# A change to a kernel

A Trainium2 kernel in raw Bass. Each change is traced through the code before it is run; then its result is given, and at the end why.

## The inputs

From the reference program:

~~~python
kernel_name = 'mk_flamingo_gated_d4_seqx_r8_9e8736'
~~~

The reference program's inputs, by name, type and shape:

~~~text
x: float32 [16, 64, 128]
ctx_1024: float32 [16, 64, 128]
itok_BxS_8_8191: int32 [16, 64]
itok_BxS2_1_8191: int32 [16, 64]
mask_BxSxS2_if1: int32 [16, 64, 64]
mask_BxS2_bk0: bool [16, 64]
g_xattn: float32 [4]
g_ffn: float32 [4]
L0_xattn_W: float32 [128, 256]
L0_xattn_b: float32 [128]
L0_ffn_Wq: float32 [128, 256]
L0_ffn_bq: float32 [256]
L0_ffn_bn_gamma: float32 [32]
L0_ffn_bn_beta: float32 [32]
L0_ffn_sub_key0: float32 [32, 16]
L0_ffn_sub_key1: float32 [32, 16]
L0_ffn_expert_down: float32 [128, 128]
L0_ffn_expert_up: float32 [128, 128]
L1_xattn_W_q: float32 [128, 128]
L1_xattn_W_k: float32 [128, 128]
L1_xattn_W_v: float32 [128, 128]
L1_xattn_W_o: float32 [128, 128]
L1_ffn_rW1: float32 [64, 128]
L1_ffn_rb1: float32 [64]
L1_ffn_ln_g: float32 [64]
L1_ffn_ln_b: float32 [64]
L1_ffn_rW2: float32 [8, 64]
L1_ffn_rb2: float32 [8]
L1_ffn_qW: float32 [8, 128, 128]
L1_ffn_qb: float32 [8, 128]
L1_ffn_kW: float32 [8, 128, 128]
L1_ffn_kb: float32 [8, 128]
L1_ffn_vW: float32 [8, 128, 128]
L1_ffn_vb: float32 [8, 128]
L1_ffn_oW: float32 [8, 128, 128]
L1_ffn_ob: float32 [8, 128]
L2_xattn_Wq: float32 [128, 128]
L2_xattn_Wk: float32 [128, 128]
L2_xattn_Wv: float32 [128, 128]
L2_xattn_Wo: float32 [128, 128]
L2_ffn_gate_w: float32 [16, 128]
L2_ffn_w1: float32 [16, 64, 128]
L2_ffn_w3: float32 [16, 64, 128]
L2_ffn_w2: float32 [16, 128, 64]
L2_ffn_sw1: float32 [64, 128]
L2_ffn_sw3: float32 [64, 128]
L2_ffn_sw2: float32 [128, 64]
L3_xattn_ln_x_g: float32 [128]
L3_xattn_ln_x_b: float32 [128]
L3_xattn_ln_l_g: float32 [128]
L3_xattn_ln_l_b: float32 [128]
L3_xattn_q_gamma: float32 [64]
L3_xattn_k_gamma: float32 [64]
L3_xattn_W_q: float32 [128, 128]
L3_xattn_W_kv: float32 [128, 256]
L3_xattn_W_out: float32 [128, 128]
L3_xattn_b_out: float32 [128]
L3_ffn_fast_b: float32 [16, 16]
L3_ffn_w_fc: float32 [512, 128]
L3_ffn_w_proj: float32 [128, 512]
L3_ffn_u: float32 [512, 16]
L3_ffn_v: float32 [16, 128]
L3_ffn_gate: float32 []
~~~

## The kernel

This version passes the check below. Parts that the changes do not touch are left out, as marked.

~~~python
from contextlib import ExitStack
import numpy as np
import concourse.bass as bass
from concourse import mybir
F32 = mybir.dt.float32
I32 = mybir.dt.int32
ACT = mybir.ActivationFunctionType
ALU = mybir.AluOpType
AX = mybir.AxisListType
P = 128
BATCH, SEQ, DIM = 16, 64, 128
TOKENS = BATCH * SEQ
TILES = TOKENS // P
HEADS, HEAD_DIM = 16, 8
HALF = 512
PK_HEADS, PK_KEYS, PK_TOP = 8, 32, 4
PK_EXPERTS = 128
PK_GROUPS = 2 * PK_HEADS
PK_FAR = PK_EXPERTS // PK_KEYS
AE, AE_HID = 8, 64
FE, FE_HID, FE_TOP = 16, 64, 4
PAIRS = FE // 2 + 1
L_HEADS, L_DIM = 2, 64
KEYS = 2 * SEQ
HIDDEN, RANK = 512, 16
CHUNKS = HIDDEN // P
EPS = 1e-5
MASKED = -1e30
SCALE8 = float(HEAD_DIM ** -0.5)
V_COLS = 32
RING_K, RING_Q, RING_V = 4, 8, 5
PAIRS_H = HEADS // 2
POOL_HEADS = 12
PACK = [
    ("ident", P), ("w1t", P), ("w2t", P), ("ones", P),
    ("rows", 5 * P),
    ("pk_wq", 2 * P), ("pk_bq", 2), ("pk_gamma", 1), ("pk_beta", 1), ("pk_keys", 2 * P),
    ("pk_group", 8), ("pk_mean", P), ("pk_down", P), ("pk_up", P),
    ("a1_q", P), ("a1_k", P), ("a1_v", P), ("a1_o", P), ("head_rows", HEADS),
# ... lines 40 to 53 left out
PACK_COLS = _at
GROUPS = ["rows", "pk_up", "head_rows", "e_ob", "e_o", "sink", "f_w2", "b_gate"]
def group_ends():
    return [OFFSET[name][0] + OFFSET[name][1] for name in GROUPS]
def build(nc, d_x, d_ctx, d_ctxt, d_pack, d_gates, d_qpos, d_kpos, d_mask, d_keep, d_out, layers=8):
    ctx = ExitStack()
    with ctx:
        def sb(name, cols, dt=F32):
            return ctx.enter_context(nc.sbuf_tensor(name, [P, cols], dt))
        def sem(name):
            return ctx.enter_context(nc.semaphore(name))
        bank = [ctx.enter_context(nc.psum_tensor(f"bank{i}", [P, HALF], F32)) for i in range(8)]
        pack = sb("pack", PACK_COLS)
        def W(name, a=0, n=None, rows=P):
            at, width = OFFSET[name]
            return pack[0:rows, at + a:at + a + (width if n is None else n)]
        X = sb("X", TOKENS)
        H = sb("H", TOKENS)
        HT = sb("HT", TOKENS)
        CT = sb("ctxT", TOKENS)
        KBD = sb("KBD", RING_K * 2 * HEADS * SEQ)
        SCR = sb("scratch", 16384)
        VM = sb("VM", RING_V * 2 * PAIRS_H * V_COLS)
        QT = sb("QT", RING_Q * P)
        KT = sb("KT", RING_Q * P)
        PB = sb("probs", 2 * HEADS * SEQ)
        PTB = sb("probsT", 2 * HEADS * SEQ)
        OTB = sb("heads_outT", 2 * P)
# ... lines 82 to 86 left out
        rstd = sb("rstd", TILES)
        neghalf = sb("neghalf", 2 * P)
        rowmax = sb("rowmax", HEADS)
        rsum = sb("rsum", 2 * HEADS)
# ... lines 91 to 95 left out
        ND = QT[:, 0:TILES * SEQ]
        MADD = QT[:, TILES * SEQ:2 * TILES * SEQ]
        small = sb("small", 512)
        GATES = sb("expert_gates", TILES * AE)
        GT = H[0:AE, :]
        OB = sb("out_bias", P)
# ... lines 102 to 106 left out
        MV = mv[:, :].rearrange("p (t c) -> p t c", c=2)
        STATS = stats[:, :].rearrange("p (t c) -> p t c", c=6)
# ... lines 109 to 127 left out
        class Order:
            def __init__(self, eng, name):
                self.eng, self.sem, self.n = eng, own[name], 0
            def mark(self, ins):
                ins.then_inc(self.sem, 1)
                self.n += 1
            def settle(self):
                self.eng.wait_ge(self.sem, self.n)
            def link(self, ins):
                self.mark(ins)
                self.settle()
        def end_layer(eng, k):
            eng.drain().then_inc(layer_end, 1)
            eng.wait_ge(layer_end, 5 * (k + 1))
        first_use = {0: (0,), 1: (1,), 2: (2,), 3: (3, 4), 4: (5,), 5: (6,), 6: (7,)}
        def norm_vector(v, order, src, dst, n):
            for t in range(TILES):
                order.mark(v.bn_stats(STATS[:, t, :], src(t)))
            order.settle()
            for t in range(TILES):
                last = v.bn_aggr(MV[:, t, :], STATS[:, t, :])
            last.then_inc(var_ready, 1)
            v.wait_ge(rstd_ready, n + 1)
            for t in range(TILES):
                v.tensor_scalar(dst(t), src(t), MV[:, t, 0:1], rstd[:, t:t + 1], ALU.subtract, ALU.mult)\
                    .then_inc(normed, 1)
        def norm_pool(g, order, n):
            g.wait_ge(var_ready, n + 1)
            order.link(g.tensor_scalar(var_eps[:, :], MV[:, :, 1], EPS, None, ALU.add))
            g.tensor_tensor(rstd[:, :], var_eps[:, :], neghalf[:, 0:TILES], ALU.pow).then_inc(rstd_ready, 1)
        def turn_tensor(pe, src, norm_n, banks=(0, 1)):
            for t in range(TILES):
                pe.wait_ge(normed, TILES * norm_n + t + 1)
                ins = pe.transpose(bank[banks[t // 4]][:, P * (t % 4):P * (t % 4) + P], src(t), ident)
                if t % 4 == 3:
                    ins.then_inc(turned, 1)
        def turn_scalar(a, n, banks=(0, 1)):
            for j in range(2):
                a.wait_ge(turned, 2 * n + j + 1)
                a.copy(HT[:, HALF * j:HALF * j + HALF], bank[banks[j]][:, :]).then_inc(ht_ready, 1)
        def x_tile(t):
            return Xt[:, t, :]
        def h_tile(t):
            return Ht[:, t, :]
        def ht(t, n=1):
            return HT[:, P * t:P * (t + n)]
        def add_to_x(v, k, half, src):
            xs = X[:, HALF * half:HALF * half + HALF]
            return v.scalar_tensor_tensor(xs, src, gate[:, k:k + 1], xs, ALU.mult, ALU.add)
        CS = small[:, 0:BATCH]
        CSB = SCR[:, 0:TOKENS]
        def l0x_vector(v, o):
            v.wait_ge(in_ctx, 16)
            o.link(v.tensor_reduce(CS, CT[:, :].rearrange("p (b s) -> p b s", b=BATCH), AX.X, ALU.add))
            v.tensor_scalar(CSB.rearrange("p (b s) -> p b s", b=BATCH),
                            CS[:, :, None].to_broadcast([P, BATCH, SEQ]), 1.0 / SEQ, None, ALU.mult)\
                .then_inc(ctx_mean, 1)
            v.wait_ge(in_x, 16)
            norm_vector(v, o, x_tile, h_tile, 0)
            v.wait_ge(gate_ready, 1)
            for j in range(2):
                v.wait_ge(l0_out, j + 1)
                add_to_x(v, 0, j, bank[2 + j][:, :])
        def l0x_tensor(pe):
            pe.wait_ge(in_pack[0], 16)
            turn_tensor(pe, h_tile, 0)
            pe.wait_ge(ctx_mean, 1)
            for t in range(TILES):
                pe.wait_ge(ht_ready, t // 4 + 1)
                out = bank[2 + t // 4][:, P * (t % 4):P * (t % 4) + P]
                pe.matmul(out, ht(t), W("w1t"), start=True, stop=False)
                pe.matmul(out, CSB[:, P * t:P * t + P], W("w2t"), start=False, stop=False)
                ins = pe.matmul(out, W("ones", rows=1), W("rows", row_at["b0"], P, rows=1), start=False, stop=True)
                if t % 4 == 3:
                    ins.then_inc(l0_out, 1)
        qa = SCR[:, 0:2048].rearrange("p (a t) -> p a t", a=2)
        qn = SCR[:, 2048:4096].rearrange("p (a t) -> p a t", a=2)
        sq = SCR[:, 4096:6144].rearrange("p (a t) -> p a t", a=2)
        sc = SCR[:, 6144:10240].rearrange("p (t g k) -> p t g k", t=TILES, g=PK_GROUPS)
        mk = SCR[:, 10240:14336].rearrange("p (t g k) -> p t g k", t=TILES, g=PK_GROUPS)
        pw = SCR[:, 14336:16384].rearrange("p (b h i k) -> p b h i k", b=2, h=PK_HEADS, i=PK_FAR)
        gelu_t = SCR[:, 0:1024]
        wg = SCR[:, 2048:3072]
        wexp = SCR[:, 3072:4096].rearrange("p (t e) -> p t e", t=TILES)
        keybd = SCR[:, 14336:14592]
        keysq = SCR[:, 14592:14848]
        pkst = small[:, 0:64]
        n2 = small[:, 64:192]
        rn = small[:, 192:320]
        top8 = small[:, 320:448]
        totals = small[:, 448:464]
        rtot = small[:, 464:480]
        rem = small[:, 480:488]
        near = small[:, 488:496]
        farw = small[:, 496:497]
        p0n = PTB[:, 0:TILES * PK_HEADS * PK_FAR]
        p0nt = p0n[:, :].rearrange("p (t h i) -> p t h i", t=TILES, h=PK_HEADS)
        knorm = PTB[:, 512:512 + 2 * P]
        pk_q, pk_qa = sem("pk_q"), sem("pk_qa")
        pk_keysq, pk_keysum, pk_keyn2, pk_keyr = sem("pk_keysq"), sem("pk_keysum"), sem("pk_keyn2"), sem("pk_keyr")
        pk_keyready = sem("pk_keyready")
        pk_rowstat, pk_stat, pk_qvar, pk_qrstd = sem("pk_rowstat"), sem("pk_stat"), sem("pk_qvar"), sem("pk_qrstd")
        pk_qn, pk_sq, pk_score, pk_norm2 = sem("pk_qn"), sem("pk_sq"), sem("pk_score"), sem("pk_norm2")
        pk_n2, pk_rn, pk_sc, pk_exp = sem("pk_n2"), sem("pk_rn"), sem("pk_sc"), sem("pk_exp")
        pk_p0, pk_pw, pk_w, pk_wt, pk_wg = sem("pk_p0"), sem("pk_pw"), sem("pk_w"), sem("pk_wt"), sem("pk_wg")
        pk_eh, pk_gelu, pk_out, pk_pwread = sem("pk_eh"), sem("pk_gelu"), sem("pk_out"), sem("pk_pwread")
        pk_scread = sem("pk_scread")
        def l0f_keys_vector(v, o):
            v.tensor_tensor(keysq, W("pk_keys"), W("pk_keys"), ALU.mult).then_inc(pk_keysq, 1)
            v.wait_ge(pk_keysum, 1)
            v.tensor_scalar(knorm[:, :], bank[2][:, 0:2 * P], 1e-24, None, ALU.max).then_inc(pk_keyn2, 1)
            v.wait_ge(pk_keyr, 1)
            v.tensor_tensor(keybd, W("pk_keys"), knorm[:, :], ALU.mult).then_inc(pk_keyready, 1)
        def l0f_vector(v, o):
            norm_vector(v, o, x_tile, h_tile, 1)
            l0f_keys_vector(v, o)
            st = pkst[:, 0:24].rearrange("p (a c) -> p a c", a=4)
            agg = pkst[:, 24:28].rearrange("p (a c) -> p a c", a=2)
            for a_ in range(2):
                for j in range(2):
                    v.wait_ge(pk_qa, 2 * a_ + j + 1)
                    o.mark(v.bn_stats(st[:, 2 * a_ + j, :], qa[:, a_, HALF * j:HALF * j + HALF]))
            o.settle()
            for a_ in range(2):
                o.mark(v.bn_aggr(agg[:, a_, :], st[:, 2 * a_:2 * a_ + 2, :].rearrange("p a c -> p (a c)")))
            o.settle()
            msq = pkst[:, 28:30]
            o.link(v.tensor_tensor(msq, agg[:, :, 0], agg[:, :, 0], ALU.mult))
            v.tensor_tensor(agg[:, :, 1], agg[:, :, 1], msq, ALU.add).then_inc(pk_rowstat, 1)
            v.wait_ge(pk_stat, 1)
            stat = pkst[:, 30:32]
            o.link(v.tensor_copy(stat, bank[2][:, 0:2]))
            mean2, qvar = pkst[:, 32:33], pkst[:, 33:34]
            o.link(v.tensor_tensor(mean2, stat[:, 0:1], stat[:, 0:1], ALU.mult))
            o.link(v.tensor_tensor(qvar, stat[:, 1:2], mean2, ALU.subtract))
            v.tensor_scalar(pkst[:, 34:35], qvar, EPS, None, ALU.add).then_inc(pk_qvar, 1)
            v.wait_ge(pk_qrstd, 1)
            scale, shift = pkst[:, 36:37], pkst[:, 37:38]
            o.link(v.tensor_tensor(scale, pkst[:, 35:36], W("pk_gamma"), ALU.mult))
            o.link(v.tensor_tensor(pkst[:, 38:39], stat[:, 0:1], scale, ALU.mult))
            o.link(v.tensor_tensor(shift, W("pk_beta"), pkst[:, 38:39], ALU.subtract))
            for a_ in range(2):
                v.tensor_scalar(qn[:, a_, :], qa[:, a_, :], scale, shift, ALU.mult, ALU.add).then_inc(pk_qn, 1)
            v.wait_ge(pk_norm2, 1)
            v.tensor_scalar(n2, bank[3][:, 0:P], 1e-24, None, ALU.max).then_inc(pk_n2, 1)
            v.wait_ge(pk_rn, 1)
            rng = rn.rearrange("p (t g) -> p t g", t=TILES)
            for t in range(TILES):
                v.wait_ge(pk_score, t + 1)
                v.tensor_tensor(sc[:, t], bank[4 + t % 4][:, :].rearrange("p (g k) -> p g k", g=PK_GROUPS),
                                rng[:, t, :, None].to_broadcast([P, PK_GROUPS, PK_KEYS]), ALU.mult)\
                    .then_inc(pk_sc, 1)
                v.wait_ge(pk_sc, 2 * t + 1)
                for g_ in range(PK_GROUPS):
                    o.mark(v.max(top8[:, 8 * g_:8 * g_ + 8], sc[:, t, g_, :]))
                o.settle()
                fourth = top8.rearrange("p (g k) -> p g k", g=PK_GROUPS)[:, :, PK_TOP - 1:PK_TOP]
                v.tensor_tensor(mk[:, t], sc[:, t], fourth.to_broadcast([P, PK_GROUPS, PK_KEYS]), ALU.is_ge)\
                    .then_inc(pk_sc, 1)
            hh = "p (h c) k -> p h c k"
            for t in range(TILES):
                v.wait_ge(pk_exp, t + 1)
                o.link(v.tensor_tensor(mk[:, t], mk[:, t], sc[:, t], ALU.mult))
                first = mk[:, t].rearrange(hh, c=2)[:, :, 0, :]
                o.mark(v.tensor_reduce(totals, mk[:, t], AX.X, ALU.add))
                o.mark(v.tensor_reduce(rem, first[:, :, PK_FAR:PK_KEYS], AX.X, ALU.add))
                o.settle()
                o.link(v.reciprocal(rtot, totals))
                rt = rtot.rearrange("p (h c) -> p h c", c=2)
                o.mark(v.tensor_tensor(near, rt[:, :, 0], rt[:, :, 1], ALU.mult))
                o.mark(v.tensor_tensor(rem, rem, rt[:, :, 0], ALU.mult))
                o.settle()
                v.tensor_tensor(p0nt[:, t], first[:, :, 0:PK_FAR],
                                near[:, :, None].to_broadcast([P, PK_HEADS, PK_FAR]), ALU.mult).then_inc(pk_p0, 1)
                o.link(v.tensor_reduce(farw, rem, AX.X, ALU.add))
                v.wait_ge(pk_pw, t + 1)
                v.tensor_reduce(wexp[:, t, :], pw[:, t % 2].rearrange("p h i k -> p (i k) h"), AX.X, ALU.add)\
                    .then_inc(pk_pwread, 1)
                v.wait_ge(pk_pwread, t + 1)
                last = wexp[:, t, PK_EXPERTS - 1:PK_EXPERTS]
                v.tensor_tensor(last, last, farw, ALU.add).then_inc(pk_w, 1)
            for j in range(2):
                v.wait_ge(pk_wt, j + 1)
                v.wait_ge(pk_gelu, j + 1)
                v.tensor_tensor(wg[:, HALF * j:HALF * j + HALF], bank[j][:, :],
                                gelu_t[:, HALF * j:HALF * j + HALF], ALU.mult).then_inc(pk_wg, 1)
            for j in range(2):
                v.wait_ge(pk_out, j + 1)
                add_to_x(v, 1, j, bank[4 + j][:, :])
        def l0f_tensor(pe):
            pe.wait_ge(pk_keysq, 1)
            pe.matmul(bank[2][:, 0:2 * P], W("ones"), keysq, start=True, stop=True).then_inc(pk_keysum, 1)
            for j in range(2):
                for a_ in range(2):
                    pass
            for a_ in range(2):
                for j in range(2):
                    pe.wait_ge(ht_ready, 2 * 1 + j + 1)
                    pe.matmul(bank[4 + 2 * a_ + j][:, :], W("pk_wq", P * a_, P), HT[:, HALF * j:HALF * j + HALF],
                              start=True, stop=True).then_inc(pk_q, 1)
            pe.wait_ge(pk_keyn2, 1)
            pe.wait_ge(pk_rowstat, 1)
            agg = pkst[:, 24:28].rearrange("p (a c) -> p a c", a=2)
            for a_ in range(2):
                ins = pe.matmul(bank[2][:, 0:2], W("pk_mean"), agg[:, a_, :], start=(a_ == 0), stop=(a_ == 1))
            ins.then_inc(pk_stat, 1)
            for a_ in range(2):
                pe.wait_ge(pk_sq, a_ + 1)
            for t in range(TILES):
                for a_ in range(2):
                    ins = pe.matmul(bank[3][:, 16 * t + 8 * a_:16 * t + 8 * a_ + 8], sq[:, a_, P * t:P * t + P],
                                    W("pk_group"), start=True, stop=True)
            ins.then_inc(pk_norm2, 1)
            pe.wait_ge(pk_qa, 4)
            pe.wait_ge(pk_keyready, 1)
            for t in range(TILES):
                if t >= 4:
                    pe.wait_ge(pk_sc, 2 * (t - 4) + 1)
                for a_ in range(2):
                    ins = pe.matmul(bank[4 + t % 4][:, 2 * P * a_:2 * P * a_ + 2 * P], qn[:, a_, P * t:P * t + P],
                                    keybd, start=True, stop=True)
                ins.then_inc(pk_score, 1)
            pe.wait_ge(pk_stat, 1)
            for j in range(2):
                if j == 0:
                    pe.wait_ge(pk_qvar, 1)
                if j == 1:
                    pe.wait_ge(pk_n2, 1)
                pe.matmul(bank[2 + j][:, :], W("pk_down"), HT[:, HALF * j:HALF * j + HALF],
                          start=True, stop=True).then_inc(pk_eh, 1)
            for t in range(TILES):
                pe.wait_ge(pk_w, t + 1)
                ins = pe.transpose(bank[t // 4][:, P * (t % 4):P * (t % 4) + P], wexp[:, t, :], ident)
                if t % 4 == 3:
                    ins.then_inc(pk_wt, 1)
            pe.wait_ge(pk_sc, 2 * TILES)
            for t in range(TILES):
                pe.wait_ge(pk_wg, t // 4 + 1)
                ins = pe.matmul(bank[4 + t // 4][:, P * (t % 4):P * (t % 4) + P], wg[:, P * t:P * t + P], W("pk_up"),
                                start=True, stop=True)
                if t % 4 == 3:
                    ins.then_inc(pk_out, 1)
        def l0f_scalar(a):
            for a_ in range(2):
                for j in range(2):
                    a.wait_ge(pk_q, 2 * a_ + j + 1)
                    a.activation(qa[:, a_, HALF * j:HALF * j + HALF], bank[4 + 2 * a_ + j][:, :], ACT.Identity,
                                 bias=W("pk_bq", a_, 1)).then_inc(pk_qa, 1)
            for a_ in range(2):
                a.wait_ge(pk_qn, a_ + 1)
                a.activation(sq[:, a_, :], qn[:, a_, :], ACT.Square).then_inc(pk_sq, 1)
            position_bias_scalar(a)
            for t in range(TILES):
                a.wait_ge(pk_sc, 2 * t + 2)
                a.activation(sc[:, t], sc[:, t], ACT.Exp).then_inc(pk_exp, 1)
            for j in range(2):
                a.wait_ge(pk_eh, j + 1)
                a.activation(gelu_t[:, HALF * j:HALF * j + HALF], bank[2 + j][:, :], ACT.Gelu).then_inc(pk_gelu, 1)
        def l0f_pool(g, o):
            norm_pool(g, o, 1)
            g.wait_ge(pk_keyn2, 1)
            g.tensor_tensor(knorm[:, :], knorm[:, :], neghalf[:, :], ALU.pow).then_inc(pk_keyr, 1)
            g.wait_ge(pk_qvar, 1)
            g.tensor_tensor(pkst[:, 35:36], pkst[:, 34:35], neghalf[:, 0:1], ALU.pow).then_inc(pk_qrstd, 1)
            g.wait_ge(pk_n2, 1)
            g.tensor_tensor(rn, n2, neghalf[:, 0:P], ALU.pow).then_inc(pk_rn, 1)
            position_bias_pool(g)
            for t in range(TILES):
                g.wait_ge(pk_p0, t + 1)
                if t == 0:
                    g.wait_ge(pk_score, TILES)
                if t >= 2:
                    g.wait_ge(pk_pwread, t - 1)
                second = mk[:, t].rearrange("p (h c) k -> p h c k", c=2)[:, :, 1, :]
                shape = [P, PK_HEADS, PK_FAR, PK_KEYS]
                g.tensor_tensor(pw[:, t % 2], p0nt[:, t][:, :, :, None].to_broadcast(shape),
                                second[:, :, None, :].to_broadcast(shape), ALU.mult).then_inc(pk_pw, 1)
        a_proj, a_q, a_k, a_v = sem("a_proj"), sem("a_q"), sem("a_k"), sem("a_v")
        a_kbd = [sem("a_kbd_pool"), sem("a_kbd_scalar")]
        a_s, a_sub, a_exp = sem("a_s"), sem("a_sub"), sem("a_exp")
        a_t, a_r = sem("a_t"), sem("a_r")
        a_norm = [sem("a_norm_pool"), sem("a_norm_vector")]
        a_sum, a_inv, a_max = sem("a_sum"), sem("a_inv"), sem("a_max")
        a_pt = [sem("a_pt0"), sem("a_pt1")]
        a_pv, a_ots, a_out, a_x = sem("a_pv"), sem("a_ots"), sem("a_out"), sem("a_x")
        a_biased, a_sloped = sem("a_biased"), sem("a_sloped")
        rope_q, rope_k = sem("rope_q"), sem("rope_k")
        lead_s, lead_n, lead_t, lead_pv, lead_out = 2, 3, 4, 5, 6
        class Attention:
            def __init__(self, first, experts, tiles_before, gate_k, wq, wk, wv, wo, self_kv, rope=False, biased=False,
                         keys=None):
                self.first, self.experts, self.n = first, experts, experts * TILES
                self.tiles_before, self.gate_k = tiles_before, gate_k
                self.wq, self.wk, self.wv, self.wo = wq, wk, wv, wo
                self.self_kv, self.rope, self.biased, self.keys = self_kv, rope, biased, keys
        spread_keys = SCR[:, 0:8192].rearrange("p (u b h k) -> p u b h k", u=RING_K, b=2, h=HEADS)
        cross1 = Attention(0, 1, 0, 2, "a1_q", "a1_k", "a1_v", "a1_o", False, biased=True, keys=spread_keys)
        moe = Attention(8, AE, 8, 3, "e_q", "e_k", "e_v", "e_o", True, keys=KBDu)
        cross2 = Attention(8 + 8 * AE, 1, 16, 4, None, None, "a2_v", "a2_o", False, rope=True, keys=KBDu)
        bias1 = KBD[:, :].rearrange("p (t h k) -> p t h k", t=TILES, h=HEADS)
        S_BANK, PT_BANK, O_BANK, PJ_BANK, Y_BANK = (0, 1), (2, 3), 4, (5, 6), 7
        PROJECTED = cross1.n + moe.n
        qb_scaled = sb("qb_scaled", AE)
        def attend_tensor(pe, A):
            for s in range(A.n + lead_out + 1):
                i = s - lead_t
                if 0 <= i < A.n:
                    g = A.first + i
                    for half in range(2):
                        pe.wait_ge(a_norm[half], g + 1)
# ... lines 438 to 444 left out
                if 0 <= i < A.n:
                    g = A.first + i
                    if A.rope:
                        pe.wait_ge(rope_q, 2)
# ... lines 449 to 463 left out
                if 0 <= i < A.n:
                    g = A.first + i
                    pe.wait_ge(a_v, g + 1)
                    for half in range(2):
# ... lines 468 to 470 left out
                    for b in range(2):
                        for j in (0, 2, 4, 6, 1, 3, 5, 7):
                            at = 1024 * (g % 2) + P * j + SEQ * b
                            ins = pe.matmul(bank[O_BANK][V_COLS * (j // 2):V_COLS * (j // 2 + 1), SEQ * b:SEQ * b + SEQ],
                                            VMu[:, g % RING_V, b, j, :], PTB[:, at:at + SEQ],
                                            start=(j % 2 == 0), stop=(j % 2 == 1))
                    ins.then_inc(a_pv, 1)
                i = s
                if i < A.n:
                    g, t, e = A.first + i, i // A.experts, i % A.experts
                    if g > 1:
                        pe.wait_ge(a_v, g - 1)
# ... lines 483 to 495 left out
                if 0 <= i < A.n:
                    g, t, e = A.first + i, i // A.experts, i % A.experts
                    pe.wait_ge(a_ots, g + 1)
                    y = bank[Y_BANK][:, 0:P]
# ... lines 500 to 507 left out
        def attend_scalar(a, A):
            for s in range(A.n + lead_pv + 1):
                i = s - 1
                if 0 <= i < A.n:
                    g, e = A.first + i, i % A.experts
                    a.wait_ge(a_proj, g + 1)
                    pj, q0 = bank[PJ_BANK[g % 2]], P * (g % RING_Q)
# ... lines 515 to 546 left out
                if 0 <= i < A.n:
                    g = A.first + i
                    for half in range(2):
                        a.wait_ge(a_t, 2 * g + half + 1)
                        if g >= 2:
                            a.wait_ge(a_pv, g - 1)
                        at = 1024 * (g % 2) + HALF * half
                        a.copy(PTB[:, at:at + HALF], bank[PT_BANK[half]][:, :]).then_inc(a_pt[half], 1)
                i = s - lead_pv
                if 0 <= i < A.n:
                    g = A.first + i
                    a.wait_ge(a_pv, g + 1)
                    if g >= 2:
# ... lines 560 to 562 left out
                if 0 <= i < A.n:
                    g = A.first + i
                    for half in range(2):
                        a.wait_ge(a_sub, 2 * g + half + 1)
                        at = 1024 * (g % 2) + HALF * half
                        a.activation(PB[:, at:at + HALF], PB[:, at:at + HALF], ACT.Exp).then_inc(a_exp, 1)
        def attend_vector(v, o, A):
            for s in range(lead_s, A.n + lead_out + 2):
                i = s - lead_n
                if 0 <= i < A.n:
                    g, t, e = A.first + i, i // A.experts, i % A.experts
                    probs = PB[:, 1024 * (g % 2):1024 * (g % 2) + 1024].rearrange("p (h k) -> p h k", h=HEADS)
                    r = rsum[:, 8 * (g % 2):8 * (g % 2) + 8]
                    sums = (rsum[:, 16:24], rsum[:, 24:32])
                    gated = GATES[:, AE * t + e:AE * t + e + 1] if A.experts > 1 else W("ones", 0, 1)
                    for half in range(2):
                        v.wait_ge(a_exp, 2 * g + half + 1)
                        v.tensor_reduce(sums[half], probs[:, 8 * half:8 * half + 8], AX.X, ALU.add)\
                            .then_inc(a_sum, 1)
                    for half in range(2):
                        v.wait_ge(a_sum, 2 * g + half + 1)
                        if A.biased:
                            o.link(v.tensor_scalar(sums[half], sums[half], 1.0, None, ALU.add))
                        v.reciprocal(sums[half], sums[half]).then_inc(a_inv, 1)
                    v.wait_ge(a_inv, 2 * g + 1)
                    v.tensor_scalar(r, sums[0], gated, None, ALU.mult).then_inc(a_r, 1)
                    v.wait_ge(a_inv, 2 * g + 2)
                    v.scalar_tensor_tensor(probs[:, 8:16], probs[:, 8:16], gated,
                                           sums[1][:, :, None].to_broadcast([P, 8, SEQ]), ALU.mult, ALU.mult)\
                        .then_inc(a_norm[1], 1)
                i = s - lead_s
                if 0 <= i < A.n:
                    g = A.first + i
                    parts = []
                    for half in range(2):
# ... lines 598 to 601 left out
                    for half, (probs, scores, m) in enumerate(parts):
                        v.wait_ge(a_s, 2 * g + half + 1)
                        if A.biased:
                            if g >= 2 and half == 0:
                                v.wait_ge(a_t, 2 * (g - 1))
                            v.tensor_tensor(probs, scores, bias1[:, i, 8 * half:8 * half + 8, :], ALU.add)\
                                .then_inc(a_biased, 1)
                            v.wait_ge(a_biased, 2 * i + half + 1)
                            scores = probs
                        v.tensor_reduce(m, scores, AX.X, ALU.max).then_inc(a_max, 1)
                    if g >= 2 and not A.biased:
                        v.wait_ge(a_t, 2 * (g - 1))
                    for half, (probs, scores, m) in enumerate(parts):
                        v.wait_ge(a_max, 2 * g + half + 1)
                        v.tensor_tensor(probs, probs if A.biased else scores, m[:, :, None].to_broadcast([P, 8, SEQ]),
                                        ALU.subtract).then_inc(a_sub, 1)
                i = s - lead_out - 1
                if 0 <= i < A.n and i % A.experts == A.experts - 1:
                    g, t = A.first + i, i // A.experts
                    v.wait_ge(a_out, g + 1)
                    v.scalar_tensor_tensor(Xt[:, t, :], bank[Y_BANK][:, 0:P], gate[:, A.gate_k:A.gate_k + 1],
                                           Xt[:, t, :], ALU.mult, ALU.add).then_inc(a_x, 1)
        def attend_pool(gp, A):
            for s in range(A.n + lead_n):
                i = s - 1
                if 0 <= i < A.n:
                    g = A.first + i
                    if A.rope:
                        gp.wait_ge(rope_k, 2)
# ... lines 631 to 634 left out
                    keys = KT[:, P * (g % RING_Q):P * (g % RING_Q) + P].rearrange("p (b k) -> p b k", b=2)
                    shape = [P, 2, POOL_HEADS, SEQ]
                    gp.tensor_tensor(A.keys[:, g % RING_K, :, 0:POOL_HEADS, :], keys[:, :, None, :].to_broadcast(shape),
                                     W("head_rows", 0, POOL_HEADS)[:, None, :, None].to_broadcast(shape), ALU.mult)\
                        .then_inc(a_kbd[0], 1)
                i = s - lead_n
                if 0 <= i < A.n:
                    g = A.first + i
                    gp.wait_ge(a_r, g + 1)
                    at = 1024 * (g % 2)
                    probs = PB[:, at:at + HALF].rearrange("p (h k) -> p h k", h=8)
                    r = rsum[:, 8 * (g % 2):8 * (g % 2) + 8]
                    gp.tensor_tensor(probs, probs, r[:, :, None].to_broadcast([P, 8, SEQ]), ALU.mult)\
                        .then_inc(a_norm[0], 1)
        def l1x_vector(v, o):
            norm_vector(v, o, x_tile, h_tile, 2)
            attend_vector(v, o, cross1)
        def l1x_pool(g, o):
            norm_pool(g, o, 2)
            attend_pool(g, cross1)
        bias_heads = bias1.rearrange("p t h k -> p h t k")
        def position_bias_scalar(a):
            for h in range(HEADS):
                ins = a.mul(bias_heads[:, h], ND.rearrange("p (t k) -> p t k", t=TILES),
                            float(np.float32((2.0 ** (-8.0 / HEADS)) ** (h + 1))))
            ins.then_inc(a_sloped, 1)
        def position_bias_pool(g):
            g.wait_ge(a_sloped, 1)
            for t in range(TILES):
                g.tensor_tensor(bias1[:, t], bias1[:, t],
                                MADD[:, SEQ * t:SEQ * t + SEQ][:, None, :].to_broadcast([P, HEADS, SEQ]), ALU.add)
        r_h, r_turned, r_relu, r_logits, r_sub, r_exp = (sem("r_h"), sem("r_turned"), sem("r_relu"), sem("r_logits"),
                                                         sem("r_sub"), sem("r_exp"))
# ... lines 668 to 674 left out
        def pick(v, o, logits, n, top, sub_sem, exp_sem, out, buf):
# ... lines 676 to 678 left out
            for t in range(TILES):
                o.mark(v.max(m8t[:, t, :], lt[:, t, :]))
            o.settle()
            o.mark(v.tensor_tensor(mt, lt, m8t[:, :, top - 1:top].to_broadcast([P, TILES, n]), ALU.is_ge))
            v.tensor_tensor(et, lt, m8t[:, :, 0:1].to_broadcast([P, TILES, n]), ALU.subtract).then_inc(sub_sem, 1)
            v.wait_ge(exp_sem, 1)
            o.settle()
# ... lines 686 to 689 left out
        def l1f_vector(v, o):
            norm_vector(v, o, x_tile, h_tile, 3)
            v.tensor_scalar(qb_scaled[:, :], W("e_qb"), SCALE8, None, ALU.mult).then_inc(r_ob, 1)
            v.wait_ge(r_h, 1)
            norm_vector(v, o, lambda t: bank[2][:, AE_HID * t:AE_HID * (t + 1)],
                        lambda t: r1[:, AE_HID * t:AE_HID * (t + 1)], 4)
            v.wait_ge(r_logits, 1)
            gt = GATES[:, :].rearrange("p (t e) -> p t e", t=TILES)
            pick(v, o, bank[3][:, 0:TILES * AE].rearrange("p (t e) -> p t e", t=TILES), AE, 2, r_sub, r_exp, gt,
                 (lg, lge, msk, m8)).then_inc(r_gates, 1)
            v.wait_ge(r_gates, 1)
            attend_vector(v, o, moe)
# ... lines 702 to 764 left out
        def l2x_vector(v, o):
            norm_vector(v, o, x_tile, h_tile, 5)
            for r in range(4):
# ... lines 768 to 773 left out
                def by_batch(x):
                    return x.rearrange("p (b s) -> p b s", b=8)
# ... lines 776 to 778 left out
                v.tensor_tensor(by_batch(t_sin[:, at:at + HALF]), by_batch(bank[3 + 2 * (r % 2)][:, :]),
                                W(f"sin{src}")[:, None, :].to_broadcast(shape), ALU.mult).then_inc(rp_b, 1)
            attend_vector(v, o, cross2)
        def l2x_pool(g, o):
            norm_pool(g, o, 5)
            for r in range(4):
                g.wait_ge(rp_b, r + 1)
                at = HALF * (r % 2)
                dst, ready = (KT, rope_k) if r < 2 else (QT, rope_q)
                g.tensor_tensor(dst[:, at:at + HALF], t_cos[:, at:at + HALF], t_sin[:, at:at + HALF], ALU.add)\
                    .then_inc(ready, 1)
            attend_pool(g, cross2)
# ... lines 791 to 800 left out
        def l2f_vector(v, o):
# ... lines 802 to 809 left out
            for r in range(2 * PAIRS):
# ... lines 811 to 818 left out
                if not shared:
                    v.wait_ge(f_gated, r + 1)
                    v.tensor_tensor(dst, bank[4 + r % 2][:, :], g_, ALU.mult).then_inc(f_act, 1)
            for j in range(2):
                v.wait_ge(f_out, j + 1)
# ... lines 824 to 897 left out
        def l3x_vector(v, o):
# ... lines 899 to 914 left out
            o.link(v.tensor_reduce(ss, sq3.rearrange("p (g d) -> p g d", d=L_DIM), AX.X, ALU.add))
            v.tensor_scalar(ssc, ss, 1.0 / L_DIM, 1e-16, ALU.mult, ALU.max).then_inc(l_sq, 1)
            v.wait_ge(l_rn, 1)
            o.link(v.tensor_scalar(rr[:, 0:16], rr[:, 0:16], float(L_DIM ** -0.5), None, ALU.mult))
            for src, at, n in ((qq, 0, 16), (kk, 16, 32)):
                x = src.rearrange("p (g d) -> p g d", d=L_DIM)
                v.tensor_tensor(x, x, rr[:, at:at + n, None].to_broadcast([P, n, L_DIM]), ALU.mult).then_inc(l_qkn, 1)
            p3 = pp.rearrange("p (h t j) -> p h t j", h=L_HEADS, t=TILES)
            for r in range(4):
# ... lines 924 to 930 left out
            for t in range(TILES):
# ... lines 932 to 935 left out
                v.tensor_tensor(on3[:, P * t:P * t + P].rearrange("p (h d) -> p h d", h=L_HEADS), o3[:, :, 0:L_DIM],
                                r_[:, :, None].to_broadcast([P, L_HEADS, L_DIM]), ALU.mult).then_inc(l_on, 1)
            for j in range(2):
                v.wait_ge(l_y, j + 1)
                add_to_x(v, 6, j, bank[6 + j][:, :])
        def l3x_pool(g, o):
            norm_pool(g, o, 7)
            norm_pool(g, o, 8)
            norm_pool(g, o, 9)
            g.wait_ge(l_sq, 1)
            g.tensor_tensor(rr, ssc, neghalf[:, 0:48], ALU.pow).then_inc(l_rn, 1)
        def l3x_tensor(pe):
            for n, src in ((8, h2), (9, h3)):
# ... lines 949 to 1017 left out
        def l3x_scalar(a):
            for n in range(2):
                for j in range(2):
# ... lines 1021 to 1023 left out
                    a.activation(dst, bank[2 * n + j][:, :].rearrange("p (b s) -> p b s", b=8), ACT.Identity,
                                 bias=b_, scale=g_).then_inc(l_cat, 1)
            for j in range(2):
                a.wait_ge(l_q, j + 1)
# ... lines 1028 to 1070 left out
        def l3f_vector(v, o):
            norm_vector(v, o, x_tile, h_tile, 10)
            def ternary(w, total, n, scale, half, neg, out, shape=None):
                def s(x):
                    return x if shape is None else x[:, None, :].to_broadcast(shape)
                o.link(v.tensor_scalar(scale, total, 1.0 / n, 1e-5, ALU.mult, ALU.max))
                o.link(v.tensor_scalar(half, scale, -0.5, None, ALU.mult))
                o.link(v.tensor_tensor(neg, w, s(half), ALU.is_lt))
                o.link(v.tensor_scalar(half, scale, 0.5, None, ALU.mult))
                o.link(v.tensor_tensor(out, w, s(half), ALU.is_gt))
                o.link(v.tensor_tensor(out, out, neg, ALU.subtract))
                return v.tensor_tensor(out, out, s(scale), ALU.mult)
            v.wait_ge(b_sum, 1)
            o.link(ternary(W("b_fc"), bank[2][:, :], P, wscale, whalf, wneg, weff))
            v.wait_ge(b_m, 1)
            v.scalar_tensor_tensor(weff, bank[3][:, :], W("b_gate"), weff, ALU.mult, ALU.add).then_inc(b_w, 1)
            v.wait_ge(b_sum2, 1)
            shape = [P, CHUNKS, P]
            def by_chunk(x):
                return x.rearrange("p (c d) -> p c d", c=CHUNKS)
# ... lines 1091 to 1131 left out
        def l3f_scalar(a):
            a.activation(wabs, W("b_fc"), ACT.Abs).then_inc(b_abs, 1)
            a.activation(pabs, W("b_proj"), ACT.Abs).then_inc(b_abs, 1)
            a.wait_ge(b_t1, 1)
            a.copy(t1, bank[3][0:RANK, :]).then_inc(b_t1s, 1)
            turn_scalar(a, 8)
            for r in range(2 * CHUNKS):
                at = HALF * (r % 2)
                a.wait_ge(b_h, r + 1)
                if r >= 2:
                    a.wait_ge(b_r2, r - 1)
                a.activation(rl[:, at:at + HALF], bank[(2, 3)[r % 2]][:, :], ACT.Relu).then_inc(b_relu, 1)
# ... lines 1144 to 1148 left out
            def load_pack(g):
                sp.dma_start(pack[:, ends[g]:ends[g + 1]], d_pack[:, ends[g]:ends[g + 1]]).then_inc(in_pack[g], 16)
# ... lines 1151 to 1171 left out
        def _(g):
            o = Order(g, "pool")
            g.memset(neghalf[:, :], -0.5).then_inc(consts, 1)
            g.wait_ge(consts, 1)
            for k in range(8):
# ... lines 1177 to 1274 left out
def lay_out(i):
    f = {k: np.asarray(v) for k, v in i.items()}
    blocks = {}
    def put(name, a, rows=P):
        a = np.asarray(a, np.float32) if a.dtype == np.float32 else a
        full = np.zeros((P, OFFSET[name][1]), np.float32)
        full[0:a.shape[0], 0:a.shape[1]] = a
        blocks[name] = full
    def col(a):
        return a.reshape(-1, 1)
# ... lines 1285 to 1335 left out
    cos = np.tile(np.cos(angle).T, (2 * HEADS, 1))
    sin = np.sin(angle).T
    sin = np.tile(np.concatenate([-sin, sin]), (HEADS, 1))
# ... lines 1339 to 1368 left out
    def by_tile(a):
        return np.ascontiguousarray(a.reshape(TILES, P, -1).transpose(1, 0, 2).reshape(P, -1))
# ... lines 1371 to 1381 left out
def kernel(**inputs):
    import concourse.bacc as _bacc
    from concourse.bass_utils import run_bass_kernel_spmd as _run
    nc = _bacc.Bacc("TRN2", target_bir_lowering=False, num_devices=1)
    arrays = {f"in_{name}": a for name, a in lay_out(inputs).items()}
    args = [nc.dram_tensor(name, a.shape, mybir.dt.from_np(a.dtype), kind="ExternalInput").ap()
            for name, a in arrays.items()]
    out = nc.dram_tensor("out", (TOKENS, DIM), F32, kind="ExternalOutput").ap()
    build(nc, *args, out)
    r = _run(nc, [arrays], core_ids=[0])
    return r.results[0]["out"].reshape(BATCH, SEQ, DIM)
~~~

## The check

Each version is built for the chip and then run in the instruction-level simulator with its race detector on. The run must end, and the outputs must be finite and agree with the reference within bounds. A version can fail by a data race, a semaphore race, a deadlock, NaN or inf, wrong values, a read of memory that it has not written, or a refusal by the build. The simulator fills memory that was never written with NaN and refuses most reads of bytes that still belong to an earlier tile.

## Change 1, to the kernel above

~~~diff
--- before.py
+++ after.py
@@ -209,8 +209,8 @@
         gelu_t = SCR[:, 0:1024]
         wg = SCR[:, 2048:3072]
         wexp = SCR[:, 3072:4096].rearrange("p (t e) -> p t e", t=TILES)
-        keybd = SCR[:, 14336:14592]
-        keysq = SCR[:, 14592:14848]
+        keybd = PTB[:, 576:576 + 2 * P]
+        keysq = PTB[:, 832:832 + 2 * P]
         pkst = small[:, 0:64]
         n2 = small[:, 64:192]
         rn = small[:, 192:320]
@@ -219,10 +219,10 @@
         rtot = small[:, 464:480]
         rem = small[:, 480:488]
         near = small[:, 488:496]
-        farw = small[:, 496:497]
+        farw = small[:, 496:504]
         p0n = PTB[:, 0:TILES * PK_HEADS * PK_FAR]
         p0nt = p0n[:, :].rearrange("p (t h i) -> p t h i", t=TILES, h=PK_HEADS)
-        knorm = PTB[:, 512:512 + 2 * P]
+        knorm = PTB[:, 512:512 + 2 * PK_KEYS]
         pk_q, pk_qa = sem("pk_q"), sem("pk_qa")
         pk_keysq, pk_keysum, pk_keyn2, pk_keyr = sem("pk_keysq"), sem("pk_keysum"), sem("pk_keyn2"), sem("pk_keyr")
         pk_keyready = sem("pk_keyready")
@@ -231,13 +231,15 @@
         pk_n2, pk_rn, pk_sc, pk_exp = sem("pk_n2"), sem("pk_rn"), sem("pk_sc"), sem("pk_exp")
         pk_p0, pk_pw, pk_w, pk_wt, pk_wg = sem("pk_p0"), sem("pk_pw"), sem("pk_w"), sem("pk_wt"), sem("pk_wg")
         pk_eh, pk_gelu, pk_out, pk_pwread = sem("pk_eh"), sem("pk_gelu"), sem("pk_out"), sem("pk_pwread")
-        pk_scread = sem("pk_scread")
+        pk_mask, pk_chosen = sem("pk_mask"), sem("pk_chosen")
         def l0f_keys_vector(v, o):
             v.tensor_tensor(keysq, W("pk_keys"), W("pk_keys"), ALU.mult).then_inc(pk_keysq, 1)
             v.wait_ge(pk_keysum, 1)
-            v.tensor_scalar(knorm[:, :], bank[2][:, 0:2 * P], 1e-24, None, ALU.max).then_inc(pk_keyn2, 1)
+            v.tensor_scalar(knorm, bank[2][:, 0:2 * PK_KEYS], 1e-24, None, ALU.max).then_inc(pk_keyn2, 1)
             v.wait_ge(pk_keyr, 1)
-            v.tensor_tensor(keybd, W("pk_keys"), knorm[:, :], ALU.mult).then_inc(pk_keyready, 1)
+            shape = [P, 4, 2 * PK_KEYS]
+            v.tensor_tensor(keybd.rearrange("p (h k) -> p h k", h=4), W("pk_keys").rearrange("p (h k) -> p h k", h=4),
+                            knorm[:, None, :].to_broadcast(shape), ALU.mult).then_inc(pk_keyready, 1)
         def l0f_vector(v, o):
             norm_vector(v, o, x_tile, h_tile, 1)
             l0f_keys_vector(v, o)
@@ -271,41 +273,45 @@
             v.wait_ge(pk_norm2, 1)
             v.tensor_scalar(n2, bank[3][:, 0:P], 1e-24, None, ALU.max).then_inc(pk_n2, 1)
             v.wait_ge(pk_rn, 1)
+            o.link(v.reciprocal(rn, rn))
             rng = rn.rearrange("p (t g) -> p t g", t=TILES)
-            for t in range(TILES):
-                v.wait_ge(pk_score, t + 1)
-                v.tensor_tensor(sc[:, t], bank[4 + t % 4][:, :].rearrange("p (g k) -> p g k", g=PK_GROUPS),
-                                rng[:, t, :, None].to_broadcast([P, PK_GROUPS, PK_KEYS]), ALU.mult)\
-                    .then_inc(pk_sc, 1)
-                v.wait_ge(pk_sc, 2 * t + 1)
-                for g_ in range(PK_GROUPS):
-                    o.mark(v.max(top8[:, 8 * g_:8 * g_ + 8], sc[:, t, g_, :]))
-                o.settle()
-                fourth = top8.rearrange("p (g k) -> p g k", g=PK_GROUPS)[:, :, PK_TOP - 1:PK_TOP]
-                v.tensor_tensor(mk[:, t], sc[:, t], fourth.to_broadcast([P, PK_GROUPS, PK_KEYS]), ALU.is_ge)\
-                    .then_inc(pk_sc, 1)
-            hh = "p (h c) k -> p h c k"
-            for t in range(TILES):
-                v.wait_ge(pk_exp, t + 1)
-                o.link(v.tensor_tensor(mk[:, t], mk[:, t], sc[:, t], ALU.mult))
-                first = mk[:, t].rearrange(hh, c=2)[:, :, 0, :]
-                o.mark(v.tensor_reduce(totals, mk[:, t], AX.X, ALU.add))
-                o.mark(v.tensor_reduce(rem, first[:, :, PK_FAR:PK_KEYS], AX.X, ALU.add))
-                o.settle()
-                o.link(v.reciprocal(rtot, totals))
-                rt = rtot.rearrange("p (h c) -> p h c", c=2)
-                o.mark(v.tensor_tensor(near, rt[:, :, 0], rt[:, :, 1], ALU.mult))
-                o.mark(v.tensor_tensor(rem, rem, rt[:, :, 0], ALU.mult))
-                o.settle()
-                v.tensor_tensor(p0nt[:, t], first[:, :, 0:PK_FAR],
-                                near[:, :, None].to_broadcast([P, PK_HEADS, PK_FAR]), ALU.mult).then_inc(pk_p0, 1)
-                o.link(v.tensor_reduce(farw, rem, AX.X, ALU.add))
-                v.wait_ge(pk_pw, t + 1)
-                v.tensor_reduce(wexp[:, t, :], pw[:, t % 2].rearrange("p h i k -> p (i k) h"), AX.X, ALU.add)\
-                    .then_inc(pk_pwread, 1)
-                v.wait_ge(pk_pwread, t + 1)
-                last = wexp[:, t, PK_EXPERTS - 1:PK_EXPERTS]
-                v.tensor_tensor(last, last, farw, ALU.add).then_inc(pk_w, 1)
+            fourth = top8.rearrange("p (g k) -> p g k", g=PK_GROUPS)[:, :, PK_TOP - 1:PK_TOP]
+            for step in range(TILES + 2):
+                t = step
+                if t < TILES:
+                    v.wait_ge(pk_score, t + 1)
+                    v.tensor_tensor(sc[:, t], bank[4 + t % 4][:, :].rearrange("p (g k) -> p g k", g=PK_GROUPS),
+                                    rng[:, t, :, None].to_broadcast([P, PK_GROUPS, PK_KEYS]), ALU.mult)\
+                        .then_inc(pk_sc, 1)
+                    v.wait_ge(pk_sc, t + 1)
+                    for g_ in range(PK_GROUPS):
+                        o.mark(v.max(top8[:, 8 * g_:8 * g_ + 8], sc[:, t, g_, :]))
+                    o.settle()
+                    v.tensor_tensor(mk[:, t], sc[:, t], fourth.to_broadcast([P, PK_GROUPS, PK_KEYS]), ALU.is_ge)\
+                        .then_inc(pk_mask, 1)
+                t = step - 1
+                if 0 <= t < TILES:
+                    v.wait_ge(pk_chosen, t + 1)
+                    first = mk[:, t].rearrange("p (h c) k -> p h c k", c=2)[:, :, 0, :]
+                    o.mark(v.tensor_reduce(totals, mk[:, t], AX.X, ALU.add))
+                    o.mark(v.tensor_reduce(rem, first[:, :, PK_FAR:PK_KEYS], AX.X, ALU.add))
+                    o.settle()
+                    o.link(v.reciprocal(rtot, totals))
+                    rt = rtot.rearrange("p (h c) -> p h c", c=2)
+                    o.mark(v.tensor_tensor(near, rt[:, :, 0], rt[:, :, 1], ALU.mult))
+                    o.mark(v.tensor_tensor(rem, rem, rt[:, :, 0], ALU.mult))
+                    o.settle()
+                    v.tensor_tensor(p0nt[:, t], first[:, :, 0:PK_FAR],
+                                    near[:, :, None].to_broadcast([P, PK_HEADS, PK_FAR]), ALU.mult).then_inc(pk_p0, 1)
+                    o.mark(v.tensor_reduce(farw[:, t:t + 1], rem, AX.X, ALU.add))
+                t = step - 2
+                if 0 <= t < TILES:
+                    v.wait_ge(pk_pw, t + 1)
+                    v.tensor_reduce(wexp[:, t, :], pw[:, t % 2].rearrange("p h i k -> p (i k) h"), AX.X, ALU.add)\
+                        .then_inc(pk_pwread, 1)
+                    v.wait_ge(pk_pwread, t + 1)
+                    last = wexp[:, t, PK_EXPERTS - 1:PK_EXPERTS]
+                    v.tensor_tensor(last, last, farw[:, t:t + 1], ALU.add).then_inc(pk_w, 1)
             for j in range(2):
                 v.wait_ge(pk_wt, j + 1)
                 v.wait_ge(pk_gelu, j + 1)
@@ -317,9 +323,6 @@
         def l0f_tensor(pe):
             pe.wait_ge(pk_keysq, 1)
             pe.matmul(bank[2][:, 0:2 * P], W("ones"), keysq, start=True, stop=True).then_inc(pk_keysum, 1)
-            for j in range(2):
-                for a_ in range(2):
-                    pass
             for a_ in range(2):
                 for j in range(2):
                     pe.wait_ge(ht_ready, 2 * 1 + j + 1)
@@ -342,7 +345,7 @@
             pe.wait_ge(pk_keyready, 1)
             for t in range(TILES):
                 if t >= 4:
-                    pe.wait_ge(pk_sc, 2 * (t - 4) + 1)
+                    pe.wait_ge(pk_sc, t - 3)
                 for a_ in range(2):
                     ins = pe.matmul(bank[4 + t % 4][:, 2 * P * a_:2 * P * a_ + 2 * P], qn[:, a_, P * t:P * t + P],
                                     keybd, start=True, stop=True)
@@ -360,7 +363,7 @@
                 ins = pe.transpose(bank[t // 4][:, P * (t % 4):P * (t % 4) + P], wexp[:, t, :], ident)
                 if t % 4 == 3:
                     ins.then_inc(pk_wt, 1)
-            pe.wait_ge(pk_sc, 2 * TILES)
+            pe.wait_ge(pk_sc, TILES)
             for t in range(TILES):
                 pe.wait_ge(pk_wg, t // 4 + 1)
                 ins = pe.matmul(bank[4 + t // 4][:, P * (t % 4):P * (t % 4) + P], wg[:, P * t:P * t + P], W("pk_up"),
@@ -373,12 +376,14 @@
                     a.wait_ge(pk_q, 2 * a_ + j + 1)
                     a.activation(qa[:, a_, HALF * j:HALF * j + HALF], bank[4 + 2 * a_ + j][:, :], ACT.Identity,
                                  bias=W("pk_bq", a_, 1)).then_inc(pk_qa, 1)
+            position_bias_scalar(a)
             for a_ in range(2):
                 a.wait_ge(pk_qn, a_ + 1)
                 a.activation(sq[:, a_, :], qn[:, a_, :], ACT.Square).then_inc(pk_sq, 1)
-            position_bias_scalar(a)
-            for t in range(TILES):
-                a.wait_ge(pk_sc, 2 * t + 2)
+            a.wait_ge(pk_n2, 1)
+            a.activation(rn, n2, ACT.Sqrt).then_inc(pk_rn, 1)
+            for t in range(TILES):
+                a.wait_ge(pk_mask, t + 1)
                 a.activation(sc[:, t], sc[:, t], ACT.Exp).then_inc(pk_exp, 1)
             for j in range(2):
                 a.wait_ge(pk_eh, j + 1)
@@ -386,22 +391,24 @@
         def l0f_pool(g, o):
             norm_pool(g, o, 1)
             g.wait_ge(pk_keyn2, 1)
-            g.tensor_tensor(knorm[:, :], knorm[:, :], neghalf[:, :], ALU.pow).then_inc(pk_keyr, 1)
+            g.tensor_tensor(knorm, knorm, neghalf[:, 0:2 * PK_KEYS], ALU.pow).then_inc(pk_keyr, 1)
             g.wait_ge(pk_qvar, 1)
             g.tensor_tensor(pkst[:, 35:36], pkst[:, 34:35], neghalf[:, 0:1], ALU.pow).then_inc(pk_qrstd, 1)
-            g.wait_ge(pk_n2, 1)
-            g.tensor_tensor(rn, n2, neghalf[:, 0:P], ALU.pow).then_inc(pk_rn, 1)
             position_bias_pool(g)
-            for t in range(TILES):
-                g.wait_ge(pk_p0, t + 1)
-                if t == 0:
-                    g.wait_ge(pk_score, TILES)
-                if t >= 2:
-                    g.wait_ge(pk_pwread, t - 1)
-                second = mk[:, t].rearrange("p (h c) k -> p h c k", c=2)[:, :, 1, :]
-                shape = [P, PK_HEADS, PK_FAR, PK_KEYS]
-                g.tensor_tensor(pw[:, t % 2], p0nt[:, t][:, :, :, None].to_broadcast(shape),
-                                second[:, :, None, :].to_broadcast(shape), ALU.mult).then_inc(pk_pw, 1)
+            for step in range(TILES + 1):
+                t = step
+                if t < TILES:
+                    g.wait_ge(pk_exp, t + 1)
+                    g.tensor_tensor(mk[:, t], mk[:, t], sc[:, t], ALU.mult).then_inc(pk_chosen, 1)
+                t = step - 1
+                if 0 <= t < TILES:
+                    g.wait_ge(pk_p0, t + 1)
+                    if t >= 2:
+                        g.wait_ge(pk_pwread, t - 1)
+                    second = mk[:, t].rearrange("p (h c) k -> p h c k", c=2)[:, :, 1, :]
+                    shape = [P, PK_HEADS, PK_FAR, PK_KEYS]
+                    g.tensor_tensor(pw[:, t % 2], p0nt[:, t][:, :, :, None].to_broadcast(shape),
+                                    second[:, :, None, :].to_broadcast(shape), ALU.mult).then_inc(pk_pw, 1)
         a_proj, a_q, a_k, a_v = sem("a_proj"), sem("a_q"), sem("a_k"), sem("a_v")
         a_kbd = [sem("a_kbd_pool"), sem("a_kbd_scalar")]
         a_s, a_sub, a_exp = sem("a_s"), sem("a_sub"), sem("a_exp")
~~~

### Trace

1. Hunks in order.
 - `keybd` becomes PTB 576:832 and `keysq` PTB 832:1088; both leave SCR.
 - `farw` widens to small 496:504, one column per tile.
 - `knorm` shrinks to PTB 512:576.
 - `pk_scread` goes; `pk_mask` and `pk_chosen` arrive.
 - The key norm uses 64 columns, broadcast over 4 blocks.
 - Vector inverts `rn`, and its two tile loops merge into a skewed loop of 10 steps.
 - PE loses an empty loop, and its `pk_sc` thresholds become `t - 3` and `TILES`.
 - Scalar runs `position_bias_scalar` earlier and gains a Sqrt into `rn`; its exps wait on `pk_mask`.
 - Pool loses its `rn` pow and the `pk_score` wait, and gains the `mk*sc` product with skewed `pw`.

2. Placement. PTB has 2*16*64 = 2048 columns. `p0n` is 8*8*4 = 256 columns (0:256), `knorm` 512:576, `keybd` 576:832, `keysq` 832:1088: disjoint. `farw` ends at 504 of 512, after `near` at 488:496. The attention that uses PTB runs in other layers, and `end_layer` orders those.

3. Is a 64-column norm enough? `matmul(bank[2][:, 0:2*P], W("ones"), keysq)` puts each column's sum on every partition. Score columns are g*32+k, with g split as `(h c)`, c=2, so 256 columns are 4 heads × 64. The same `keybd` serves a_=0 and a_=1, so heads h and h+4 already share keys. Equality among the four blocks depends on `lay_out`, whose `pk_keys` line is left out; the printed sharing agrees with one key set for all heads. Shapes match: [P,4,64] on both inputs and on the output. PE waits `pk_keyn2` before rewriting bank 2, and `pk_keyready` before reading `keybd`.

4. Reciprocal norm. Vector writes `n2` and increments `pk_n2`; Scalar waits for 1, writes sqrt into `rn` and increments `pk_rn`; Vector waits, then links `v.reciprocal(rn, rn)`. n2 is at least 1e-24, so its root is at least about 1e-12 and the reciprocal is finite. Scalar's Sqrt is legal on SBUF; the Trainium skill's ScalarE page says the compiler normally places the table loads for switching sets. Its measured sqrt error, up to 58 ULP, is small in fp32.

5. Does `top8` get overwritten while the mask still reads it? The old wait `2t+1` counted the preceding mask; the new `pk_sc >= t+1` does not count it by name. At step 1: mask(0) issues, then sc(1), then the wait for `pk_sc` 2, then the max instructions. sc(1) follows mask(0) on Vector, which the Trainium skill's PSUM page calls a strict FIFO, and the skill's VectorE page says the next op does not start until the pipe empties after each op. Thus the wait on sc(1)'s completion also covers mask(0)'s read. The max→mask dependency has its own `o.settle()`.

6. Score banks. t=4 writes bank 4 and waits `pk_sc >= 1`, which is sc(0)'s read. t=7 waits 4, sc(3). The final `pk_sc >= 8` equals the eight increments, so `pk_up` into banks 4 and 5 follows all reads.

7. Exp and product. Scalar's exp(t) waits `pk_mask >= t+1`, after max and mask have read sc[t]. Pool waits `pk_exp >= t+1`, multiplies mk in place and increments `pk_chosen`; Vector waits that before reducing. Pool rereads mk[t] in `pw` only after `pk_p0 >= t+1`, which Vector gives after `pk_chosen >= t+1`, so Pool's write-to-read dependency passes through a semaphore despite the independent cores.

8. Deadlock by hand.
 - Vector step 0: sc0, mask0.
 - Step 1: sc1, mask1, waits chosen 1 (Pool step 0 needs exp 1), gives p0 1.
 - Step 2: mask2, waits chosen 2 (first half of Pool step 1), gives p0 2, then waits `pk_pw` 1, whose Pool wait is p0 1.
 - Step 5: waits chosen 5 (Pool step 4, after pw(2), which waits pwread 1 from Vector step 2); then pk_pw 4 comes from pw(3), with pwread 2 from step 3.
 - Step 8: chosen 8, p0 8, pk_pw 7.
 - Step 9: pk_pw 8, from Pool step 8 with pwread 6, given at step 7.
 No cycle. Pool's earlier `a_sloped` wait is met by Scalar before its Square.

9. `rem`, `near` and `farw` reuse. In steps 1 to 7 the max group's settle precedes the next `rem` write. At step 8 that group is absent, but step 7 waited `pk_pwread` 6 from a reduction issued after farw(6). The read of farw[t], two steps later, follows its `pk_pwread` wait. Each tile has its own column, so farw(t+1) does not clobber it.

10. The removed `pk_score >= 8` wait. It protected pw (14336:16384) from `keybd`/`keysq`, which no longer live there. Did it guard another alias too? `wexp` is SCR 3072:4096, and qn's a=1 half is the same range, read by PE score matmuls. wexp(t) writes 3072+128t to 3200+128t, exactly qn[:,1] for tile t. For t=0 the write falls in step 2, after Vector waited `pk_score >= 3`; tiles 3 onward may still be running, but they read columns from 3456 up. For t=7 all eight scores are in. So each write follows its own reader. `wg` on 2048:3072 comes after `pk_wt`, hence after all `pk_w`. Scalar's Square read of qn finished before `pk_norm2`.

11. `gelu_t` at 0:1024 overlaps qa. Scalar writes it after exp(7), hence after Vector's masks, which follow the `qn` reads of qa.

12. Earlier position bias: who makes ND and MADD? Those lines are left out. Every l0f function is printed and none writes them. Scalar reaches the multiplication after `pk_q >= 4`, which PE gives after `ht_ready` 4, which rests on `normed` and `rstd_ready` of norm 1. Thus work that Vector or Pool did before this layer's function is still ordered ahead, and `end_layer` covers the layer before. bias1 lives in KBD, outside PTB and SCR. Pool still waits `a_sloped`.

13. `pk_down` into bank 2 still waits `pk_qvar`, into bank 3 `pk_n2`; neither line moved. `pk_rn` now has only Scalar's increment, and each new semaphore has one producer.

14. Weighing. No certain fault was found. The riskiest access is wexp(t) over qn while scores still run; `v.wait_ge(pk_score, t + 1)` two steps earlier closes it because the columns coincide tile for tile. Remaining doubt is the hidden `pk_keys` layout and the hidden writers of ND. The forecast is a pass.

Verdict before the run: it passes the check (chance of passing: 87 in 100).

### Result

The version passed the check.

## Why change 1 passed

A near version failed with a data race:

~~~text
RaceCondition: Single-core race (core 0)
WRITE(scratch) without proper synchronization with prior op READ(scratch) which is PE instruction #75, but this WRITE is only synchronized with PE instructions through #67.
Prior Instruction I-3108 :  PE Matmult out=[dt.float32@bank5_set+256:[[512, 128], [1, 256]]] in=[dt.float32@scratch_set+14336:[[16384, 128], [1, 256]], dt.float32@scratch_set+3712:[[16384, 128], [1, 128]]] start_tensor_calc=True stop_tensor_calc=True tile_size=(128, 128) tile_position=(0, 0)  update:S[pk_score]++1
[cut]
~~~

From that version to this one:

~~~diff
--- before.py
+++ after.py
@@ -210,6 +210,6 @@
         wg = SCR[:, 2048:3072]
         wexp = SCR[:, 3072:4096].rearrange("p (t e) -> p t e", t=TILES)
-        keybd = SCR[:, 14336:14592]
-        keysq = SCR[:, 14592:14848]
+        keybd = PTB[:, 576:576 + 2 * P]
+        keysq = PTB[:, 832:832 + 2 * P]
         pkst = small[:, 0:64]
         n2 = small[:, 64:192]
~~~

The easiest place to break is the reuse of SCR 14336:15360. `pw[:, 0]` holds 8*4*32 = 1024 columns there, and the old `keybd` sat at 14336:14592 in the same range. The change drops Pool's `g.wait_ge(pk_score, TILES)` and lets Vector give `pk_p0` 1 in step 1, after only `v.wait_ge(pk_score, t + 1)` with t = 1. Six tiles' scores may then still read `keybd`. The line that keeps this right is `keybd = PTB[:, 576:576 + 2 * P]`.

The near version keeps `keybd = SCR[:, 14336:14592]`. Its message names I-3108, which reads scratch at 14336 (`keybd`) and 3712 = 3072 + 5*128 (`qn`, tile 5, second half), into bank 5. It is PE instruction #75, and the write is synchronised through #67. At two matmuls a tile, #67 is tile 1's last, which is exactly `pk_score` 2. The printed part of the message names no writer; by the code it is Pool's first `pw` product, the only write into `keybd`'s columns that is ordered after `pk_score` 2 and no later score.

In the kernel before the change the `TILES` wait protected this, and so did Vector's order, which gave `pk_p0` 1 only after its first loop had waited for `pk_score` 8; the merged loop takes that second guard away. The rule, from the message: a write by one engine needs synchronisation with another engine's prior read of those bytes.

On a chip. No chip run of this version is shown, and a pass in the simulator leaves that open.

The trace in hindsight. The forecast was right. Step 10 decided it: the removed wait guarded pw at 14336:16384 from `keybd`, now in PTB.

Step 5 is false in "the next op does not start until the pipe empties after each op". The VectorE page adds that a next op that is not held starts earlier. The step's close needs only the in-order queue and the wait on sc(1).

Step 9 miscounts in "two steps later": `farw[t]` is written in step t + 1 and read in step t + 2, one step later, still behind the `pk_pwread` wait.

Step 10 is false in "after `pk_wt`, hence after all `pk_w`" for the first half of `wg`: `pk_wt` 1 follows only `pk_w` 4. The write is safe because Vector issues it after its loop, which has waited for `pk_score` 8.

Step 14 ranks `wexp` over `qn` as riskiest. That access is closed tile by tile, as step 10 shows; the near run broke at `keybd`.

Step 3 (`pk_keys` layout) and step 12 (writers of ND and MADD) rested on left-out lines, as did the layer order in step 2; the pass settles them for the simulator only.

To carry over. When a wait is removed from a kernel that overlays buffers in one scratch tensor, list every buffer in the range written after it and check that each reader is either finished by another wait or moved elsewhere.
